# A change to a kernel

A Trainium2 kernel in raw Bass. Each change is traced through the code before it is run; then its result is given, and at the end why.

## The inputs

From the reference program:

~~~python
kernel_name = 'mk_early_fusion_d1_tok_img768_r4_4321bd'
~~~

The reference program's inputs, by name, type and shape:

~~~text
x: float32 [4, 3, 64, 64]
txt: float32 [4, 128, 192]
L0_tok_conv_w: float32 [192, 3, 4, 4]
L0_tok_conv_b: float32 [192]
L0_tok_k_w: float32 [96, 192]
L0_tok_k_b: float32 [96]
L0_tok_v_w: float32 [96, 192]
L0_tok_v_b: float32 [96]
L0_tok_q_w: float32 [96, 192]
L0_tok_q_b: float32 [96]
L0_tok_proj_w: float32 [192, 96]
L0_tok_proj_b: float32 [192]
L0_attn_Wqkv: float32 [192, 576]
L0_attn_bqkv: float32 [576]
L0_attn_Wb1: float32 [192, 128]
L0_attn_Wb2: float32 [128, 60]
L0_attn_temperature: float32 [1]
L0_attn_Wproj: float32 [192, 192]
L0_attn_bproj: float32 [192]
L0_attn_ln_w: float32 [192]
L0_attn_ln_b: float32 [192]
L0_attn_mn_w: float32 [16]
L0_attn_mn_b: float32 [16]
L0_ffn_router_w: float32 [8, 192]
L0_ffn_w1: float32 [8, 512, 192]
L0_ffn_w2: float32 [8, 192, 512]
~~~

## The kernel

This version passes the check below. Parts that the changes do not touch are left out, as marked.

~~~python
from contextlib import ExitStack
from math import log, prod
import concourse.bass as bass
from concourse import mybir
ALU = mybir.AluOpType
ACT = mybir.ActivationFunctionType
F32 = mybir.dt.float32
F16 = mybir.dt.float16
BF16 = mybir.dt.bfloat16
I32 = mybir.dt.int32
U32 = mybir.dt.uint32
AX_X = mybir.AxisListType.X
P = 128
B = 4
NI = 256
D = 192
DC = D // 2
KD = 96
NP1 = 3 * 4 * 4 + 1
CT = 3
T = B * CT
IT = NI // P
H = 12
DH = D // H
SLOT = 4 * DH
# ... lines 26 to 29 left out
FS = 4.0
HIDDEN = -1e30
VE = DH + 1
R = 128
# ... lines 34 to 54 left out
EPS = 1e-5
# ... lines 56 to 58 left out
def build(nc, A, x2_dram, y_dram, out):
    with ExitStack() as ctx:
        def sb(name, shape, dt=F32):
            return ctx.enter_context(nc.sbuf_tensor(name, shape, dt))
        def sem(name):
            return ctx.enter_context(nc.semaphore(name))
        bank = [ctx.enter_context(nc.psum_tensor(f"bank{i}", [P, 512], F32)) for i in range(8)]
        def parts_of(name, *shapes):
            sizes = [prod(s[1:]) for s in shapes]
            whole = places.setdefault(name, sb(name, [P, max_words[name]]) if name not in places else None)
            views, at_ = [], 0
            for shape, n in zip(shapes, sizes):
                view = whole[0:shape[0], at_:at_ + n]
                names = "abc"[:len(shape) - 1]
                if len(names) > 1:
                    view = view.rearrange("p (" + " ".join(names) + ") -> p " + " ".join(names), **dict(zip(names, shape[1:])))
                views.append(view)
                at_ += n
# ... lines 77 to 86 stand in the diff
        (x2,) = parts_of("second_place", (P, 2, CT * D))
        x2 = x2.rearrange("p b (c d) -> p b c d", d=D)
        xn, eb, th, g1, g1T, xs = parts_of("third_place", (P, 2, D), (P, 2, 2 * D), (P, 2, R), (P, 2, R), (P, 2, P), (P, 2 * D))
        xs = xs.bitcast(F16).rearrange("p (b n) -> p b n", b=2)
        osq, keep, ls, ex, pb, tmp, selsum, tot, inc, sel2 = parts_of(
            "third_place", (P, 2, H * DH), (P, E, T), (P, T, E), (P, T, E), (P, T, E), (P, T, E), (P, T, E), (P, E, T), (P, E, T), (P, 2 * T * E))
        osq = osq.rearrange("p v (h e) -> p v h e", e=DH)
        sel2 = sel2.rearrange("p (k t e) -> p k t e", k=2, e=E)
        wv, pjb = parts_of("fourth_place", (NP1, D), (1, D))
        (passed,) = parts_of("fourth_place", (1, NSP, E))
        ident = sb("ident", [P, P])
        ident16 = sb("ident16", [P, P], F16)
        ident_b = sb("ident_b", [P, P], BF16)
        hidden = sb("hidden", [P, P], BF16)
        before = sb("before", [P, P])
        ones = sb("ones", [P, P])
        headmask = sb("headmask", [P, G, HG, VE])
# ... lines 104 to 109 left out
        cwb = sb("cwb", [DC, 2, NP1])
# ... lines 111 to 114 left out
        wq = at_half[:].rearrange("p v i g l -> p (v i g l)").bitcast(F32)[:, 0:2 * (3 * D + R + E)].rearrange("p (c n) -> p c n", c=2)
# ... lines 116 to 125 left out
        w_half = sb("w_half", [P, 2, 2, 3 * D + R + E], F16)
        lnw = sb("lnw", [P, 2])
        lnb = sb("lnb", [P, 2])
        wb2 = sb("wb2", [R, 4 * H])
        wp = sb("wp", [DC + 1, 2, D + E])
        mnw = sb("mnw", [DC, 1])
        mnb = sb("mnb", [DC, 1])
        bp = sb("bp", [DC + 1, D])
# ... lines 134 to 137 left out
        nwt = sb("nwt", [P, 6, CT * H])
# ... lines 139 to 142 left out
        qk = sb("qk", [P, T, 2 * H, 4, DH], F16)
# ... lines 144 to 148 left out
        wpT = [v[:].rearrange("p t h -> p (t h)")[0:DC, 0:2 * (DC + 1)].rearrange("p (k n) -> p k n", k=2) for v in (ga, gb)]
        v32 = sb("v32", [P, T * H, DH])
        vg = sb("vg", [P, T * H, 2, VE], F16)
        state = sb("state", [P, G * HG * VE])
        st_half = sb("st_half", [P, 2, 2, G * HG * VE], F16)
        den_sq = sb("den_sq", [P, 2, CT * H])
        den_eps = sb("den_eps", [P, 1])
        vmean = sb("vmean", [P, 2, H])
        oT = sb("oT", [DC + 1, CT, 2, P])
        xr = sb("xr", [P, 2 * CT, 2 * D], F16)
        wr = sb("wr", [DC, 2, E])
# ... lines 160 to 223 left out
        s_step = sem("step")
# ... lines 225 to 265 left out
        s_gated = sem("gated")
        s_vhigh_ready = sem("vhigh_ready")
        s_vg_ready = sem("vg_ready")
        s_t0_full = sem("t0_full")
        s_t0_free = sem("t0_free")
        s_t1_full = sem("t1_full")
        s_t1_free = sem("t1_free")
        s_at_mm = sem("at_mm")
        s_athigh_ready = sem("athigh_ready")
        s_atlow_ready = sem("atlow_ready")
        s_state_mm = sem("state_mm")
        s_state32 = sem("state32")
        s_sthigh_ready = sem("sthigh_ready")
        s_state_ready = sem("state_ready")
# ... lines 280 to 285 stand in the diff
        s_x2_ready = sem("x2_ready")
        s_last_oT_mm = sem("last_oT_mm")
        s_last_oT = sem("last_oT")
        s_last_proj = sem("last_proj")
        s_pair_proj = sem("pair_proj")
        s_r2_ready = sem("r2_ready")
        s_xhi_ready = sem("xhi_ready")
        s_xlo_ready = sem("xlo_ready")
        s_x2_stored = [sem(f"x2_stored{i}") for i in range(2)]
        s_w_loaded = [sem(f"w_loaded{i}") for i in range(2 * T // CT)]
        s_w_high = sem("w_high")
        s_w_low = sem("w_low")
        s_iota_ready = sem("iota_ready")
        s_ls_ready = sem("ls_ready")
# ... lines 300 to 331 left out
        PT = T - CT
# ... lines 333 to 339 left out
        use0, use1 = turns(4, PT), turns(5, PT - 2)
# ... lines 341 to 354 left out
        def twice(t, n):
            return eb[:, t % 2, n * D:(n + 1) * D].rearrange("p (h e) -> p h e", e=DH).unsqueeze(2).broadcast_to([P, H, 2, DH])
# ... lines 357 to 361 left out
        num = bank[6][:, 0:H * VE].rearrange("p (h e) -> p h e", e=VE)
        yt = [v[:, 0:T * D].rearrange("p (t d) -> p t d", t=T) for v in (v32[:].rearrange("p t e -> p (t e)"), late)]
        block = ctx.enter_context(nc.Block())
        @block.sync
        def _(sp):
# ... lines 367 to 382 left out
            for dst, src_ in ((wq[:, :, 0:3 * D + R], A["wq"]), (lnw[:], A["lnw"]), (lnb[:], A["lnb"]), (bq, A["bqkv"]),
                             (wb2[:], A["wb2"]), (wp[0:DC, :, 0:D], A["wp"]), (mnw[:], A["mnw"]), (mnb[:], A["mnb"]),
                             (bp[DC:DC + 1, :], A["bproj"]), (temp[:], A["temp"]), (wr[:], A["wr"])):
# ... lines 386 to 413 left out
        def _(pool):
# ... lines 415 to 419 left out
            pool.memset(ident[:], 0.0).then_inc(s_pool_step, 1)
# ... lines 421 to 425 left out
            pool.memset(ln_fs[:], log(FS)).then_inc(s_pool_step, 1)
            step[0] = 7
            pool.wait_ge(s_pool_step, 7)
            for m in (ident, ident16, ident_b):
# ... lines 430 to 435 left out
            link(pool.affine_select(out=headmask[:], in_=headmask[:], compare_op=ALU.is_ge, fill=0.0, base=0,
                                    pattern=[[0, G], [-SLOT, HG], [0, VE]], channel_multiplier=1))
            pool.affine_select(out=headmask[:], in_=headmask[:], compare_op=ALU.is_ge, fill=0.0, base=SLOT - 1,
                               pattern=[[0, G], [SLOT, HG], [0, VE]], channel_multiplier=-1).then_inc(s_const_ready, 1)
# ... lines 440 to 459 left out
            def gated_values(b):
                w = slice(b * CT * H, (b + 1) * CT * H)
                g_ = gate1[:].rearrange("p t h -> p (t h)")[:, w]
                pool.tensor_tensor(v32[:, w, :], v32[:, w, :], g_.unsqueeze(2).broadcast_to([P, CT * H, DH]), ALU.mult).then_inc(s_gated, 1)
            def values_low(b):
                w = slice(b * CT * H, (b + 1) * CT * H)
                pool.wait_ge(s_vhigh_ready, b + 1)
                pool.tensor_tensor(vg[:, w, 1, 0:DH], v32[:, w, :], vg[:, w, 0, 0:DH], ALU.subtract).then_inc(s_vg_ready, 1)
            def rows_low(b):
                pool.wait_ge(s_xhi_ready, 2 * (b + 1))
                xrow, xf = xr[:, b % 2 * CT:(b % 2 + 1) * CT, :], x2[:, b % 2, :, :]
                pool.tensor_tensor(xrow[:, :, P:2 * P], xf[:, :, 0:P], xrow[:, :, 0:P], ALU.subtract).then_inc(s_xlo_ready, 1)
                pool.tensor_tensor(xrow[:, :, P + D:2 * D], xf[:, :, P:D], xrow[:, :, 2 * P:P + D], ALU.subtract).then_inc(s_xlo_ready, 1)
# ... lines 473 to 481 stand in the diff
            for t in range(1, T):
                if t < B:
                    pool.wait_ge(s_at_mm, 2 * t + 1)
                    gated_values(t)
# ... lines 486 to 491 stand in the diff
                    normed_heads(t // CT - 1)
                if t - 2 in rows_at:
                    pool.wait_ge(s_at_mm, 2 * t + 1)
                    rows_low(rows_at[t - 2])
            for b in range(1, B):
                rows_low(b)
            def gather(i):
                if i >= 4:
                    pool.wait_ge(s_xe_mm, i - 3)
                pool.indirect_dma_start(xg[:, i % 4, :], None, x2_dram, bass.IndirectOffsetOnAxis(ap=tok_row[:, i:i + 1], axis=0),
                                        bounds_check=NTOK - 1, oob_is_err=False).then_inc(s_gathered[i % 4], 16)
            def scatter(i):
                pool.wait_ge(s_y_ready, i + 1)
# ... lines 505 to 519 left out
        def _(pe):
# ... lines 521 to 557 left out
            def prob_t(b):
# ... lines 559 to 564 left out
                for n in range(IT):
                    for j in range(IT):
                        mm = pe.transpose(bank[2 + b % 2][:, j * NI + n * P:j * NI + (n + 1) * P], prob[:, b % 2, n, j * P:(j + 1) * P], ident[:])
# ... lines 568 to 588 left out
            for j in range(2):
                pe.matmul(bank[7][:, D:D + E], ones[0:DC, :], wr[:, j, :], start=(j == 0), stop=(j == 1))
# ... lines 591 to 595 left out
            for c in range(2):
                mm = pe.matmul(bank[7][DC:DC + 1, 0:D], mnb[:, 0:1], wp[0:DC, c, 0:D], start=(c == 0), stop=(c == 1))
# ... lines 598 to 607 left out
            for j in range(2):
                rows = DC + j
                for k in range(2):
                    c0 = (2 * j + k) * (DC + 1)
                    mm = pe.transpose(bank[7][0:DC, c0:c0 + rows], wp[0:rows, j, k * DC:(k + 1) * DC], ident[0:rows, 0:rows])
# ... lines 613 to 615 left out
            for j in range(2):
                rows = DC + j
# ... lines 618 to 630 left out
            def projected(out_, t, c0, c1):
                x_, w = xT[:, t % 2], w_half[:, :, :, c0:c1]
# ... lines 633 to 648 left out
            def values_hidden(t):
# ... lines 650 to 652 left out
                projected(bank[4 + t % 2][:, 0:D + R + E], t, 2 * D, 3 * D + R + E).then_inc(s_vb_mm, 1)
            def hidden_t(t):
# ... lines 655 to 657 left out
                pe.transpose(bank[6][:, 0:P], g1[:, t % 2, :], ident[:]).then_inc(s_gT_mm, 1)
# ... lines 659 to 690 left out
            def masked_scores(t, half):
# ... lines 692 to 697 left out
                for i in range(HG):
                    pe.matmul(bank[2 + 2 * half + i][:, 0:GB * P].rearrange("p (g l) -> p g l", g=GB), ident_b[:], hidden[:].unsqueeze(1).broadcast_to([P, GB, P]),
# ... lines 700 to 709 left out
            def state_step(t):
                b, c = divmod(t, CT)
                pe.wait_ge(s_vg_ready, b + 1)
                if t == 0:
                    pe.wait_ge(s_pr_ready, T)
                else:
                    pe.wait_ge(s_state32, b * 2 + c)
                for g in range(G):
                    for v in range(2):
                        mm = pe.matmul(bank[7][:, g * HG * VE:(g + 1) * HG * VE],
                                       qk[:, t, H + g * HG:H + (g + 1) * HG].rearrange("p h s e -> p (h s e)"),
                                       vg[:, t * H + g * HG:t * H + (g + 1) * HG, v, :],
                                       start=(c == 0 and g == 0 and v == 0), stop=(c == 1 and g == G - 1 and v == 1), skip_group_check=True)
                mm.then_inc(s_state_mm, 1)
            def state_numerators(t):
                b, c = divmod(t, CT)
                if t == 0:
                    pe.wait_ge(s_gT_ready, T)
                else:
                    pe.wait_ge(s_o_ready, t)
                if c:
                    pe.wait_ge(s_state_ready, 2 * b + c)
                    for g in range(G):
                        w = slice(g * HG * VE, (g + 1) * HG * VE)
                        for v in range(2):
                            mm = pe.matmul(num[:, g * HG:(g + 1) * HG, :], qT[:, t % 2, g * P:(g + 1) * P], st_half[:, (t - 1) % 2, v, w],
                                           start=(g == 0 and v == 0), stop=False, skip_group_check=True)
                    mm.then_inc(s_stnum_mm, 1)
            def numerators(t, half):
                c = t % CT
                for n in (2 * half, 2 * half + 1):
                    i, g0 = n % 2, n // 2 * GB
                    pe.wait_ge(s_atlow_ready, 4 * t + n + 1)
                    for g in range(g0, g0 + GB):
                        hh = g * HG + i
                        for a_, v in ((0, 0), (0, 1), (1, 0)):
                            mm = pe.matmul(num[:, hh, :], at_half[:, a_, i, g, :], vg[:, t * H + hh, v, :],
                                           start=(c == 0 and n == 0 and g == 0 and a_ == 0 and v == 0), stop=(n == 3 and g == G - 1 and a_ == 1), skip_group_check=True)
                    mm.then_inc(s_num_mm, 1)
            def outputs_t(t):
                b, c = divmod(t, CT)
                pe.wait_ge(s_t0_free, use0["o", t])
# ... lines 752 to 758 stand in the diff
                pe.wait_ge(s_t1_free, use1["o", t])
                if t == 0:
                    pe.wait_ge(s_wpr_ready, 2)
                for j in range(2):
                    mm = pe.matmul(bank[1][:, 0:D + E], oT[0:DC + j, t % 2, j, :], wp[0:DC + j, j, :], start=(j == 0), stop=(j == 1))
                mm.then_inc(s_t1_full, 1)
            masked_scores(0, 0)
            masked_scores(0, 1)
            heads_t(1)
            state_step(0)
            state_numerators(0)
            for t in range(T + 1):
                if t < T:
# ... lines 772 to 776 left out
                if t < T:
                    numerators(t, 1)
                if t + 1 < T:
                    masked_scores(t + 1, 1)
                if 0 <= t - 4 < PT:
                    outputs_t(t - 4)
                if 0 <= t - 5 < PT - 2:
                    project(t - 5)
                if t + 1 < T:
                    if (t + 1) % CT < 2:
                        state_step(t + 1)
                    state_numerators(t + 1)
            def last_outputs_t(i):
                mm = None
# ... lines 791 to 797 stand in the diff
                for j in range(2):
                    mm = pe.matmul(place, rows[0:DC + j, j, :], wp[0:DC + j, j, :], start=(j == 0), stop=(j == 1))
                return mm
            def column(bk, n):
                return bank[bk][:, n * (D + E):(n + 1) * (D + E)]
            pe.wait_ge(s_atlow_ready, 4 * T)
            pe.wait_ge(s_t0_free, use0["o", PT - 1] + 1)
            project_to(column(5, 0), oT[:, (PT - 2) % 2])
            project_to(column(5, 1), oT[:, (PT - 1) % 2]).then_inc(s_pair_proj, 1)
            pe.wait_ge(s_ohat_ready, B)
            last_outputs_t(0)
            last_outputs_t(1).then_inc(s_last_oT_mm, 1)
            pe.wait_ge(s_last_oT, 1)
            project_to(column(4, 0), oT[:, 0])
            project_to(column(4, 1), oT[:, 1]).then_inc(s_last_proj, 1)
            pe.wait_ge(s_ohat_ready, B + 1)
# ... lines 814 to 910 left out
        def _(act):
            def weights_high(n):
                w, high, _low = staged(n)
                act.wait_ge(s_w_loaded[n], 16 * (2 if jobs[n][0] == "w1b" else 1))
                act.activation(high, w, ACT.Copy, scale=WS).then_inc(s_w_high, 1)
            for dst, src_ in ((wq[0:DC, 0, 3 * D + R:], A["wr"][:, 0, :]), (wq[DC:P, 0, 3 * D + R:], A["wr"][0:P - DC, 1, :]),
                              (wq[0:D - P, 1, 3 * D + R:], A["wr"][P - DC:DC, 1, :]), (wq[D - P:P, 1, 3 * D + R:], A["wr"][P - DC:DC, 1, :])):
                act.dma_start(dst, src_).then_inc(s_wr_loaded, 16)
            act.wait_ge(s_setup_mm, 2)
            act.activation(wv, bank[2][0:NP1, 0:D], ACT.Copy).then_inc(s_wv_ready, 1)
            for i in range(2):
                act.wait_ge(s_g_mm, i + 1)
                act.activation(gsb[:, i * 512:(i + 1) * 512], bank[7][0:NP1, :], ACT.Copy).then_inc(s_g_ready, 1)
# ... lines 924 to 927 left out
            for i in range(B):
                act.wait_ge(s_vp_mm, i + 1)
                act.activation(vs[:, i * IT:(i + 1) * IT, :].rearrange("p a d -> p (a d)"), bank[5 + i % 2][:, 0:IT * D], ACT.Copy).then_inc(s_vp_ready, 1)
# ... lines 931 to 938 left out
            def himg(b):
                act.wait_ge(s_himg_mm, b + 1)
                act.wait_ge(s_rinv_ready, b + 1)
                for n in range(IT):
                    i = b * IT + n
                    act.activation(h[:, b * CT + n, :], bank[5 + b % 2][:, n * D:(n + 1) * D], ACT.Copy, scale=rinv[:, i:i + 1]).then_inc(s_himg_ready, 1)
# ... lines 945 to 947 left out
            for b in range(B):
# ... lines 949 to 951 left out
                if b == 1:
                    act.wait_ge(s_wq_ready, 5)
                    act.activation(w_half[:, 0, :, :], wq, ACT.Copy).then_inc(s_wqhigh_ready, 1)
                    act.wait_ge(s_bq_ready, 1)
                    act.activation(bias_half[:, 0, :], bq, ACT.Copy).then_inc(s_wqhigh_ready, 1)
            act.wait_ge(s_wpT_mm, 2)
            for j in range(2):
                act.activation(wpT[j][:, :, 0:DC + j], bank[7][0:DC, 2 * j * (DC + 1):2 * (j + 1) * (DC + 1)].rearrange("p (k n) -> p k n", k=2)[:, :, 0:DC + j],
                               ACT.Copy).then_inc(s_wpT_ready, 1)
            act.wait_ge(s_wpr_mm, 1)
            for j in range(2):
                act.activation(wp[0:DC + j, j, D:D + E], bank[7][0:DC + j, 400 + j * E:400 + (j + 1) * E], ACT.Copy).then_inc(s_wpr_ready, 1)
            def x_high(t):
# ... lines 965 to 967 left out
                act.activation(xs[:, t % 2, 0:P], xn[:, t % 2, 0:P], ACT.Copy).then_inc(s_xhigh_ready, 1)
                act.activation(xs[:, t % 2, 2 * P:P + D], xn[:, t % 2, P:D], ACT.Copy).then_inc(s_xhigh_ready, 1)
            x_high(0)
            x_high(1)
            for t in range(T + 2):
                if t < T:
# ... lines 974 to 977 left out
                    act.activation(eb[:, t % 2, :], bank[2 + t % 2][:, 0:2 * D], ACT.Exp, bias=ln_fs[:, 0:1], scale=1.0 / FS).then_inc(s_exp_ready, 1)
# ... lines 979 to 983 left out
                    act.activation(th[:, t % 2, :], bank[4 + t % 2][:, D:D + R], ACT.Tanh, scale=sh[:, t:t + 1]).then_inc(s_tanh_ready, 1)
                    act.activation(v32[:, t * H:(t + 1) * H, :], bank[4 + t % 2][:, 0:D].rearrange("p (h e) -> p h e", e=DH), ACT.Copy,
                                   scale=1.0 / VS).then_inc(s_v_ready, 1)
                if 1 <= t <= T:
# ... lines 988 to 990 left out
                    act.activation(g1T[:, (t - 1) % 2, :], bank[6][:, 0:P], ACT.Copy).then_inc(s_gT_ready, 1)
                if t >= 2:
                    act.wait_ge(s_pr_mm, t - 1)
                    act.activation(pr[:, t - 2, :], bank[7][:, 0:4 * H], ACT.Copy, scale=sh[:, t - 2:t - 1]).then_inc(s_pr_ready, 1)
                if t < T:
# ... lines 996 to 998 left out
                    for n in range(2):
                        act.activation(half_of(t, n, 0), twice(t, n), ACT.Copy).then_inc(s_fhigh_ready, 1)
            def heads_t(t):
# ... lines 1002 to 1006 left out
                act.activation(qT[:, t % 2, :], bank[0][:, 0:G * P // 2].bitcast(F16), ACT.Copy).then_inc(s_t0_free, 1)
                act.wait_ge(s_t1_full, use1["tr", t] + 1)
                act.activation(kT[:, t % 2, :], bank[1][:, 0:G * P // 2].bitcast(F16), ACT.Copy).then_inc(s_t1_free, 1)
# ... lines 1010 to 1025 left out
            def values_high(b):
                act.wait_ge(s_gated, b + 1)
                act.activation(vg[:, b * CT * H:(b + 1) * CT * H, 0, 0:DH], v32[:, b * CT * H:(b + 1) * CT * H, :], ACT.Copy).then_inc(s_vhigh_ready, 1)
            def rows_high(b):
                act.wait_ge(s_r2_ready, (1, 2, 2, 3)[b])
                if b >= 2:
                    act.wait_ge(s_xlo_ready, 2 * (b - 1))
                for t in range(b * CT, (b + 1) * CT):
                    act.activation(x2[:, b % 2, t % CT, :], h[:, t, :], ACT.Identity, bias=nwt[:, 4, t:t + 1], scale=r2[:, t:t + 1]).then_inc(s_x2_ready, 1)
                act.wait_ge(s_x2_ready, (b + 1) * CT)
                if b >= 2:
                    act.wait_ge(s_x2_stored[b % 2], 16)
                xrow, xf = xr[:, b % 2 * CT:(b % 2 + 1) * CT, :], x2[:, b % 2, :, :]
                act.activation(xrow[:, :, 0:P], xf[:, :, 0:P], ACT.Copy).then_inc(s_xhi_ready, 1)
                act.activation(xrow[:, :, 2 * P:P + D], xf[:, :, P:D], ACT.Copy).then_inc(s_xhi_ready, 1)
            def head_outputs(t):
                b, c = divmod(t, CT)
# ... lines 1043 to 1048 stand in the diff
            def state_high(t):
                act.wait_ge(s_state32, st_count(t) + 1)
                act.activation(st_half[:, t % 2, 0, :], state[:], ACT.Copy).then_inc(s_sthigh_ready, 1)
            values_high(0)
            heads_t(1)
            state_high(0)
            for t in range(T + 1):
                if t + 1 < T:
                    scores_high(t + 1, 0)
                    scores_high(t + 1, 1)
                if t + 2 < T:
                    heads_t(t + 2)
                if t < T:
                    head_outputs(t)
# ... lines 1063 to 1065 left out
                if 0 <= t - 4 < PT:
                    act.wait_ge(s_t0_full, use0["o", t - 4] + 1)
                    act.activation(oT[0:DC, (t - 4) % 2, :, :].rearrange("p c n -> p (c n)"), bank[0][0:DC, 0:2 * P], ACT.Copy).then_inc(s_t0_free, 1)
# ... lines 1069 to 1077 left out
            for i, w in ((0, 4 * P), (1, 2 * P)):
                act.wait_ge(s_last_oT_mm, i + 1)
                act.activation(oT[0:DC, 2 * i:2 * i + w // (2 * P), :, :].rearrange("p b c n -> p (b c n)"), bank[2 + i][0:DC, 0:w], ACT.Copy).then_inc(s_last_oT, 1)
# ... lines 1081 to 1085 left out
            act.activation(xg.rearrange("p k (a n) -> p (k a) n", n=P), ident16[:].unsqueeze(1).broadcast_to([P, 4 * 2 * D // P, P]), ACT.Copy, scale=0.0).then_inc(s_xg_clear, 1)
            act.wait_ge(s_cole_ready, 1)
            act.activation(colb[:, :, 0, :], cole, ACT.Copy, scale=row1[:, 0:1]).then_inc(s_colb_ready, 1)
# ... lines 1089 to 1095 left out
            def high_t(i, k, first=False):
# ... lines 1097 to 1099 left out
                act.activation(actT[:, k, 0, :], bank[6][:, 0:FI // 2].bitcast(F16), ACT.Copy).then_inc(s_actT_high, 1)
# ... lines 1101 to 1110 left out
            for b in range(B):
                act.wait_ge(s_y_loaded[0][b], 16)
                for t in range(b * CT, (b + 1) * CT):
                    act.activation(yt[0][:, t, :], yt[0][:, t, :], ACT.Copy, scale=gate[:, 0, t:t + 1]).then_inc(s_first_scaled, 1)
        @block.vector
        def _(dve):
            step = [0]
            def link(ins):
                step[0] += 1
                ins.then_inc(s_step, 1)
                dve.wait_ge(s_step, step[0])
            def after(ins):
                step[0] += 1
                ins.then_inc(s_step, 1)
                return step[0]
            def rsqrt_steps(y, a, w, ready=None, sq=None):
                sq = nwt[:, 5, 0:w] if sq is None else sq
                yi = y.bitcast(I32)
                n = after(dve.tensor_scalar(yi, a.bitcast(I32), 1, None, ALU.logical_shift_right))
                yield
                dve.wait_ge(s_step, n)
                n = after(dve.tensor_scalar(yi, yi, -1.0, RSQRT_MAGIC, ALU.mult, ALU.add))
                for i in range(3):
                    yield
                    dve.wait_ge(s_step, n)
                    n = after(dve.tensor_tensor(sq, y, y, ALU.mult))
                    yield
                    dve.wait_ge(s_step, n)
                    n = after(dve.scalar_tensor_tensor(out=sq, in0=sq, scalar=-0.5, in1=a, op0=ALU.mult, op1=ALU.mult))
                    yield
                    dve.wait_ge(s_step, n)
# ... lines 1142 to 1144 left out
                    n = after(dve.scalar_tensor_tensor(out=y, in0=sq, scalar=1.5, in1=y, op0=ALU.add, op1=ALU.mult))
                yield
                dve.wait_ge(s_step, n)
            dve.memset(ones[:], 1.0).then_inc(s_ones_ready, 1)
            dve.memset(w_half[D - P:D - P + 2, 1, 1, 3 * D:3 * D + R + E], 0.0).then_inc(s_ones_ready, 1)
            dve.memset(xT[D - P:D - P + 2, :, 3, :], 1.0).then_inc(s_ones_ready, 1)
            dve.memset(oT[DC:DC + 1, :, :, :], 1.0).then_inc(s_ones_ready, 1)
            link(dve.memset(vg[:, :, 0, DH:VE], 1.0))
            link(dve.memset(vg[:, :, 1, DH:VE], 0.0))
            link(dve.memset(den_eps[:], EPS ** 0.5 * 1e-6 * FS ** 2))
# ... lines 1155 to 1158 left out
            def weights_low(n, halves=(0, 1)):
                dve.wait_ge(s_w_high, n + 1)
                for half in halves:
                    w, high, low = staged(n, half)
                    ins = dve.scalar_tensor_tensor(out=low, in0=w, scalar=WS, in1=high, op0=ALU.mult, op1=ALU.subtract)
# ... lines 1164 to 1173 left out
            def centred(values, mean, ready):
                heads = values.rearrange("p (h e) -> p h e", e=DH)
                link(dve.tensor_reduce(mean, heads, AX_X, ALU.add))
                dve.scalar_tensor_tensor(out=heads, in0=mean.unsqueeze(2).broadcast_to([values.shape[0], H, DH]), scalar=-1.0 / DH,
                                         in1=heads, op0=ALU.mult, op1=ALU.add).then_inc(ready, 1)
            def biases():
# ... lines 1180 to 1182 left out
                dve.tensor_tensor(wp[DC:DC + 1, 1, 0:D], bank[7][DC:DC + 1, 0:D], bp[DC:DC + 1, :], ALU.add).then_inc(s_wp_ready, 1)
                n = after(dve.tensor_tensor(bq[:, 0:512], bank[4][0:1, 0:512], bq[:, 0:512], ALU.add))
                n = after(dve.tensor_tensor(bq[:, 512:3 * D], bank[7][0:1, 0:3 * D - 512], bq[:, 512:3 * D], ALU.add))
                dve.wait_ge(s_step, n)
                for w, scale in ((slice(0, 2 * D), FS), (slice(2 * D, 3 * D), VS)):
                    n = after(dve.tensor_scalar(bq[:, w], bq[:, w], scale, None, ALU.mult))
                n = after(dve.tensor_scalar(htemp[:], temp[:], 0.1, 2.0, ALU.max, ALU.min))
                dve.wait_ge(s_step, n)
                centred(bq[:, 2 * D:3 * D], vmean[0:1, 0, :], s_bq_ready)
                dve.wait_ge(s_wr_loaded, 16 * 4)
                sums = bank[7][:, D:D + E].unsqueeze(1).broadcast_to([P, 2, E])
                wrows = wq[:, :, 3 * D + R:]
                n = after(dve.scalar_tensor_tensor(out=wrows, in0=sums, scalar=-1.0 / D, in1=wrows, op0=ALU.mult, op1=ALU.add))
                dve.scalar_tensor_tensor(out=wr[:], in0=sums[0:DC], scalar=-1.0 / D, in1=wr[:], op0=ALU.mult, op1=ALU.add).then_inc(s_wr_ready, 1)
                dve.wait_ge(s_step, n)
                dve.tensor_scalar(wrows, wrows, RS, None, ALU.mult).then_inc(s_wq_ready, 1)
                n = after(dve.tensor_scalar(htemp[:], htemp[:], 0.5, None, ALU.mult))
            def weight_scales():
                for c in range(2):
                    n = after(dve.tensor_scalar(wq[:, c, 2 * D:3 * D], wq[:, c, 2 * D:3 * D], lnw[:, c:c + 1], VS, ALU.mult, ALU.mult))
                    dve.tensor_scalar(wq[:, c, 0:2 * D], wq[:, c, 0:2 * D], lnw[:, c:c + 1], FS, ALU.mult, ALU.mult).then_inc(s_wq_ready, 1)
                    dve.tensor_scalar(wp[0:DC, c, 0:D], wp[0:DC, c, 0:D], mnw[:, 0:1], None, ALU.mult).then_inc(s_wp_ready, 1)
                    dve.wait_ge(s_step, n)
# ... lines 1206 to 1209 left out
            def two_norms(t0, t1):
                n = t1 - t0
                a, r = nwt[:, 0, 0:2 * n], nwt[:, 1, 0:2 * n]
                link(dve.tensor_scalar(a[:, 0:n], mv[:, t0:t1, 1], EPS, None, ALU.add))
                link(dve.scalar_tensor_tensor(out=a[:, n:2 * n], in0=a[:, 0:n], scalar=EPS, in1=mv[:, t0:t1, 1], op0=ALU.mult, op1=ALU.add))
# ... lines 1215 to 1272 left out
            for t in range(T):
# ... lines 1274 to 1278 left out
                link(dve.tensor_scalar(eb[:, t % 2, :], eb[:, t % 2, :], FS, None, ALU.min))
# ... lines 1280 to 1283 left out
                dve.tensor_scalar(raw[:, t, :], bank[4 + t % 2][:, D + R:D + R + E], std[:, t:t + 1], 1.0 / RS, ALU.mult, ALU.mult)
                if t >= 2:
                    dve.wait_ge(s_gT_mm, t - 1)
                dve.scalar_tensor_tensor(out=g1[:, t % 2, :], in0=th[:, t % 2, :], scalar=1.0, in1=bank[4 + t % 2][:, D:D + R],
# ... lines 1288 to 1310 left out
            dve.wait_ge(s_gate_tanh, 2)
            link(dve.tensor_scalar(gate1[:], gate1[:], 0.5, 1.5, ALU.mult, ALU.add))
            first = slice(0, CT * H)
            dve.tensor_tensor(v32[:, first, :], v32[:, first, :], gate1[:].rearrange("p t h -> p (t h)")[:, first].unsqueeze(2).broadcast_to([P, CT * H, DH]),
                              ALU.mult).then_inc(s_gated, 1)
            def second_norm(b0, b1):
                ts = slice(b0 * CT, b1 * CT)
                n_ = (b1 - b0) * CT
                va, r, nm = nwt[:, 2, 0:n_], r2[:, ts], nwt[:, 4, ts]
                n = after(dve.tensor_scalar(va, mv[:, ts, 1], EPS, None, ALU.add))
                yield
                dve.wait_ge(s_step, n)
                yield from rsqrt_steps(r, va, n_, sq=nwt[:, 2, T:T + n_])
# ... lines 1324 to 1336 stand in the diff
                if b < B - 1:
                    if b:
                        dve.wait_ge(s_ohat_ready, b)
                    for _ in rsqrt_steps(r, va, CT * H, s_rstd_ready):
                        yield
                    return
# ... lines 1343 to 1349 stand in the diff
                dve.tensor_tensor(hr[:, tt, :], bank[1][:, 0:D + E], hr[:, tt, :], ALU.add).then_inc(s_t1_free, 1)
                yield
                dve.wait_ge(s_t1_free, u + 1)
                n = after(dve.bn_stats(stat[:, tt, :], h[:, tt, :]))
                yield
                dve.wait_ge(s_step, n)
                n = after(dve.bn_aggr(mv[:, tt, :], stat[:, tt, :]))
                yield
                dve.wait_ge(s_step, n)
            def go_on(chain):
                next(chain, None)
            def finish(chain):
                for _ in chain:
                    pass
            def state_product(t):
# ... lines 1365 to 1368 left out
                dve.tensor_tensor(state[:], bank[7][:, 0:H * VE],
# ... lines 1370 to 1373 left out
            dve.tensor_tensor(vg[:, first, 1, 0:DH], v32[:, first, :], vg[:, first, 0, 0:DH], ALU.subtract).then_inc(s_vg_ready, 1)
# ... lines 1375 to 1378 left out
            def pair_sum():
                ts = slice(PT - 2, PT)
                dve.wait_ge(s_pair_proj, 1)
                n = after(dve.tensor_tensor(hr[:, ts, :], bank[5][:, 0:2 * (D + E)].rearrange("p (t d) -> p t d", t=2), hr[:, ts, :], ALU.add))
                yield
                dve.wait_ge(s_step, n)
                for t in range(PT - 2, PT):
                    n = after(dve.bn_stats(stat[:, t, :], h[:, t, :]))
                    yield
                dve.wait_ge(s_step, n)
                for t in range(PT - 2, PT):
                    n = after(dve.bn_aggr(mv[:, t, :], stat[:, t, :]))
                yield
                dve.wait_ge(s_step, n)
            chain = iter(())
            for t in range(T):
                if t and t % CT == 0:
                    chain = head_norm(t // CT - 1)
                if t in rows_at:
                    chain = second_norm(rows_at[t], rows_at[t] + 1)
                go_on(chain)
                if t + 1 < T:
                    for n in range(2):
                        scores_low(t + 1, n)
                        go_on(chain)
# ... lines 1404 to 1410 stand in the diff
                    if (t + 1) % CT < 2:
                        state_product(t + 1)
                        go_on(chain)
                    for n in range(2, 4):
                        scores_low(t + 1, n)
                        go_on(chain)
                if t >= 5:
# ... lines 1418 to 1423 stand in the diff
                    for k in range(WIN // 2):
                        n_const = after(dve.memset(pow8[:].rearrange("p (a k) -> p a k", a=2)[:, :, k], float(8 ** k)))
                    dve.wait_ge(s_step, n_const)
                    link(dve.memset(keep[:, :, 0:1], 0.0))
            def bt(v, n=E):
                return v.unsqueeze(2).broadcast_to([P, T, n])
            def be(v):
                return v.unsqueeze(1).broadcast_to([P, T, E])
            def pair_rows():
                yield from pair_sum()
                yield from second_norm(1, B - 1)
            head_var(T - 1)
            rows = pair_rows()
# ... lines 1437 to 1439 left out
            n_last = after(dve.tensor_tensor(hr[:, PT:T - 1, :], bank[4][:, 0:2 * width].rearrange("p (t d) -> p t d", t=2), hr[:, PT:T - 1, :], ALU.add))
            go_on(rows)
            dve.wait_ge(s_step, n_last)
            for t in range(PT, T - 1):
# ... lines 1444 to 1449 left out
            def first_of(eq, dst):
                n = after(dve.tensor_tensor(eq, eq, be(iota_e[:]), ALU.mult))
                yield
                dve.wait_ge(s_step, n)
                n = after(dve.tensor_reduce(mx, eq, AX_X, ALU.min))
                yield
                dve.wait_ge(s_step, n)
                n = after(dve.tensor_tensor(dst, be(iota_e[:]), bt(mx), ALU.is_equal))
                yield
                dve.wait_ge(s_step, n)
            def selection():
                n = after(dve.tensor_reduce(mx, raw, AX_X, ALU.max))
                yield
                dve.wait_ge(s_step, n)
                n = after(dve.tensor_tensor(ls, raw, bt(mx), ALU.subtract))
                yield
                dve.wait_ge(s_step, n)
                n = after(dve.tensor_scalar(tmp, ls, 0.0, None, ALU.is_equal))
                yield
                dve.wait_ge(s_step, n)
                yield from first_of(tmp, sel[:, 0, :, :])
                n = after(dve.scalar_tensor_tensor(out=pb, in0=sel[:, 0, :, :], scalar=-1e30, in1=ls, op0=ALU.mult, op1=ALU.add))
                yield
                dve.wait_ge(s_step, n)
                n = after(dve.tensor_reduce(mx, pb, AX_X, ALU.max))
                yield
                dve.wait_ge(s_step, n)
                n = after(dve.tensor_tensor(tmp, pb, bt(mx), ALU.is_equal))
                yield
                dve.wait_ge(s_step, n)
                yield from first_of(tmp, sel[:, 1, :, :])
                dve.tensor_tensor(selsum, sel[:, 0, :, :], sel[:, 1, :, :], ALU.add).then_inc(s_sel_ready, 1)
            def last_rows():
                n = after(dve.bn_stats(stat[:, T - 1, :], h[:, T - 1, :]))
                yield
                dve.wait_ge(s_step, n)
                for t in range(PT, T):
                    n = after(dve.bn_aggr(mv[:, t, :], stat[:, t, :]))
                yield
                dve.wait_ge(s_step, n)
                yield from second_norm(B - 1, B)
# ... lines 1491 to 1498 left out
            n_tiles = after(dve.tensor_scalar(cnti[:], inc[:, :, T - 1], float(P - 1), None, ALU.add))
            n_before = after(dve.tensor_tensor(tot, inc, tot, ALU.subtract))
            dve.wait_ge(s_step, n_tiles)
            n_tiles = after(dve.tensor_scalar(cnti[:], cnti[:], 7, None, ALU.logical_shift_right))
            dve.wait_ge(s_step, n_before)
            n_before = after(dve.tensor_tensor(tmp, bank[0][:, 0:T * E].rearrange("p (t e) -> p t e", e=E), tot.rearrange("p e t -> p t e"), ALU.add))
            dve.wait_ge(s_step, n_tiles)
# ... lines 1506 to 1510 left out
            link(dve.tensor_tensor(sel2, sel[:], tmp.unsqueeze(1).broadcast_to(both), ALU.mult))
# ... lines 1512 to 1517 left out
            dve.tensor_tensor(cole, iota_p[:, 0:NSP].unsqueeze(1).broadcast_to([P, 2 * T, NSP]),
                              slotf[:, 0, :].unsqueeze(2).broadcast_to([P, 2 * T, NSP]), ALU.is_equal).then_inc(s_cole_ready, 1)
            for n in range(2 * T // E):
                dve.tensor_tensor(cola[:, n * E:(n + 1) * E, :], iota_p16[:].unsqueeze(1).broadcast_to([P, E, P]),
                                  slotf[:, 1, n * E:(n + 1) * E].unsqueeze(2).broadcast_to([P, E, P]), ALU.is_equal).then_inc(s_onehot_ready, 1)
                if n == 0:
                    dve.wait_ge(s_cole_ready, 1)
                    dve.tensor_tensor(colb[:, :, 1, :], cole, choice1[:].unsqueeze(2).broadcast_to([P, 2 * T, NSP]), ALU.mult).then_inc(s_colb_ready, 1)
            link(dve.tensor_tensor(passed, cnt[0:1, 1, :].unsqueeze(1).broadcast_to([1, NSP, E]),
                                   iota_p[0:1, 0:NSP].unsqueeze(2).broadcast_to([1, NSP, E]), ALU.is_le))
# ... lines 1528 to 1538 left out
            for n, i in enumerate(WINDOWS):
                ins = dve.tensor_tensor(packf[:, n, :], expf[:, i:i + WIN], pow8[:], ALU.mult)
# ... lines 1541 to 1615 left out
def kernel(**inputs):
# ... lines 1617 to 1621 left out
    two = lambda w: np.ascontiguousarray(w.reshape(2, DC, -1).transpose(1, 0, 2))
# ... lines 1623 to 1626 left out
    wb2 = a["L0_attn_Wb2"].reshape(R, H, 5)
    lay = {
# ... lines 1629 to 1642 left out
        "mnw": np.tile(a["L0_attn_mn_w"], DC // DH)[:, None],
        "mnb": np.tile(a["L0_attn_mn_b"], DC // DH)[:, None],
        "bproj": a["L0_attn_bproj"][None],
        "temp": np.broadcast_to(a["L0_attn_temperature"][None], (P, 1)),
# ... lines 1647 to 1660 left out
~~~

## The check

Each version is built for the chip and then run in the instruction-level simulator with its race detector on. The run must end, and the outputs must be finite and agree with the reference within bounds. A version can fail by a data race, a semaphore race, a deadlock, NaN or inf, wrong values, a read of memory that it has not written, or a refusal by the build. The simulator fills memory that was never written with NaN and refuses most reads of bytes that still belong to an earlier tile. The race detector takes semaphore waits and drains, with what follows from them, as order. Queue order serves between TensorE's matmuls and transposes, except in the row-tile case below; on another engine it does not order a compute instruction's write after an earlier compute instruction's read, whatever the distance. It also counts as data races, when nothing orders them, two engines on one PSUM bank and 32-partition quadrant, reads included; two matmuls from different row tiles of one tiling mode into one bank and quadrant; and two Pool instructions in which different Q7 cores both read or both write the same 16 partitions, the cores being counted from each operand's start partition. A wait on an engine's compute instruction covers its earlier compute instructions. Most reads of SBUF or PSUM bytes last written under another tensor's name are refused, padding included.

## Change 1, to the kernel above

~~~diff
--- before.py
+++ after.py
@@ -77,10 +77,11 @@
             assert at_ <= max_words[name]
             return views
         places = {}
-        max_words = {"first_place": 2 * CT * D, "second_place": 2 * CT * D, "fourth_place": 2 * D, "third_place": 2 * (D + 2 * D + 3 * R + D)}
+        max_words = {"first_place": 2 * CT * H * VE, "second_place": 2 * CT * D, "fourth_place": 2 * D, "third_place": 2 * (D + 2 * D + 3 * R + D)}
         wtok, btok, pjt = parts_of("first_place", (DC, 2, 3 * KD), (1, 3 * KD), (KD, D))
-        (o,) = parts_of("first_place", (P, 2, CT * H * DH))
-        o = o.rearrange("p b (h e) -> p b h e", e=DH)
+        (o_den,) = parts_of("first_place", (P, 2, CT * H * VE))
+        o_den = o_den.rearrange("p b (h e) -> p b h e", e=VE)
+        o = o_den[:, :, :, 0:DH]
         (bias_half,) = parts_of("first_place", (1, 3 * D))
         bias_half = bias_half.bitcast(F16).rearrange("p (v n) -> p v n", v=2)
         bq, pr = parts_of("second_place", (1, 3 * D), (P, T, 4 * H))
@@ -280,6 +281,7 @@
         s_stnum_mm = sem("stnum_mm")
         s_num_mm = sem("num_mm")
         s_o_ready = sem("o_ready")
+        s_osq_ready = sem("osq_ready")
         s_var_ready = sem("var_ready")
         s_ohat_ready = sem("ohat_ready")
         s_rstd_ready = sem("rstd_ready")
@@ -473,9 +475,16 @@
             def state_low(t):
                 pool.wait_ge(s_sthigh_ready, st_count(t) + 1)
                 pool.tensor_tensor(st_half[:, t % 2, 1, :], state[:], st_half[:, t % 2, 0, :], ALU.subtract).then_inc(s_state_ready, 1)
+            def squares(t):
+                b, c = divmod(t, CT)
+                pool.wait_ge(s_o_ready, t + 1)
+                if t >= 2:
+                    pool.wait_ge(s_var_ready, t - 1)
+                ot = o[:, b % 2, c * H:(c + 1) * H, :]
+                pool.tensor_tensor(osq[:, t % 2], ot, ot, ALU.mult).then_inc(s_osq_ready, 1)
             def normed_heads(b):
                 pool.wait_ge(s_rstd_ready, b + 1)
-                pool.tensor_tensor(o[:, b % 2], o[:, b % 2], nwt[:, 1, :].unsqueeze(2).broadcast_to([P, CT * H, DH]), ALU.mult).then_inc(s_ohat_ready, 1)
+                pool.tensor_tensor(v32[:, b * CT * H:(b + 1) * CT * H, :], o[:, b % 2], nwt[:, 1, :].unsqueeze(2).broadcast_to([P, CT * H, DH]), ALU.mult).then_inc(s_ohat_ready, 1)
             pool.wait_ge(s_gated, 1)
             pool.wait_ge(s_vg_ready, 1)
             state_low(0)
@@ -486,6 +495,8 @@
                 if t % CT == 2 and t // CT + 1 < B:
                     pool.wait_ge(s_at_mm, 2 * t + 1)
                     values_low(t // CT + 1)
+                if t <= PT:
+                    squares(t - 1)
                 if t % CT < 2:
                     state_low(t)
                 if t % CT == 0:
@@ -752,7 +763,7 @@
                 pe.wait_ge(s_ohat_ready, b + 1)
                 for j in range(2):
                     mm = pe.transpose(bank[0][0:DC, j * P:(j + 1) * P],
-                                      o[:, b % 2, c * H:(c + 1) * H, :].rearrange("p h e -> p (h e)")[:, j * DC:(j + 1) * DC], ident[:])
+                                      v32[:, t * H:(t + 1) * H, :].rearrange("p h e -> p (h e)")[:, j * DC:(j + 1) * DC], ident[:])
                 mm.then_inc(s_t0_full, 1)
             def project(t):
                 pe.wait_ge(s_t0_free, use0["o", t] + 1)
@@ -791,7 +802,7 @@
                 for j in range(2):
                     c0 = i % 2 * 2 * P + j * P
                     mm = pe.transpose(bank[2 + i // 2][0:DC, c0:c0 + P],
-                                      o[:, (B - 1) % 2, i * H:(i + 1) * H, :].rearrange("p h e -> p (h e)")[:, j * DC:(j + 1) * DC], ident[:])
+                                      v32[:, (PT + i) * H:(PT + i + 1) * H, :].rearrange("p h e -> p (h e)")[:, j * DC:(j + 1) * DC], ident[:])
                 return mm
             def project_to(place, rows):
                 mm = None
@@ -1043,6 +1054,9 @@
                 act.wait_ge(s_num_mm, 4 * (t + 1))
                 if t >= 2:
                     act.wait_ge(s_var_ready, t - 1)
+                if b < B - 1:
+                    act.activation(o_den[:, b % 2, c * H:(c + 1) * H, :], num, ACT.Copy).then_inc(s_o_ready, 1)
+                    return
                 act.activation(osq[:, t % 2], num[:, :, 0:DH], ACT.Square)
                 act.activation(o[:, b % 2, c * H:(c + 1) * H, :], num[:, :, 0:DH], ACT.Copy)
                 act.activation(den_sq[:, b % 2, c * H:(c + 1) * H], num[:, :, DH], ACT.Square, bias=den_eps[:, 0:1], scale=EPS ** 0.5).then_inc(s_o_ready, 1)
@@ -1324,13 +1338,25 @@
                 dve.scalar_tensor_tensor(out=nm, in0=mv[:, ts, 0], scalar=-1.0, in1=r, op0=ALU.mult, op1=ALU.mult).then_inc(s_r2_ready, 1)
             def head_var(t):
                 b, c = divmod(t, CT)
-                dve.wait_ge(s_o_ready, t + 1)
+                if b < B - 1:
+                    dve.wait_ge(s_osq_ready, t + 1)
+                else:
+                    dve.wait_ge(s_o_ready, t + 1)
                 dve.tensor_reduce(nwt[:, 3 * (b % 2), c * H:(c + 1) * H], osq[:, t % 2], AX_X, ALU.add).then_inc(s_var_ready, 1)
             def head_norm(b, c0=0, c1=CT):
                 w = slice(c0 * H, c1 * H)
                 ob = o[:, b % 2, w, :]
                 va, r = nwt[:, 3 * (b % 2), w], nwt[:, 1, w]
                 dve.wait_ge(s_var_ready, b * CT + c1)
+                if b < B - 1:
+                    dve.wait_ge(s_o_ready, (b + 1) * CT)
+                    den = den_sq[:, b % 2, :]
+                    n = after(dve.tensor_scalar(den, o_den[:, b % 2, :, DH], EPS ** 0.5, EPS ** 0.5 * 1e-6 * FS ** 2, ALU.mult, ALU.add))
+                    yield
+                    dve.wait_ge(s_step, n)
+                    n = after(dve.tensor_tensor(den, den, den, ALU.mult))
+                    yield
+                    dve.wait_ge(s_step, n)
                 n = after(dve.scalar_tensor_tensor(out=va, in0=va, scalar=1.0 / DH, in1=den_sq[:, b % 2, w], op0=ALU.mult, op1=ALU.add))
                 yield
                 dve.wait_ge(s_step, n)
@@ -1343,7 +1369,7 @@
                 if c0 == 0:
                     dve.wait_ge(s_ohat_ready, b)
                 yield from rsqrt_steps(r, va, (c1 - c0) * H)
-                dve.tensor_tensor(ob, ob, r.unsqueeze(2).broadcast_to([P, (c1 - c0) * H, DH]), ALU.mult).then_inc(s_ohat_ready, 1)
+                dve.tensor_tensor(v32[:, (b * CT + c0) * H:(b * CT + c1) * H, :], ob, r.unsqueeze(2).broadcast_to([P, (c1 - c0) * H, DH]), ALU.mult).then_inc(s_ohat_ready, 1)
             def tile_sum(tt):
                 u = use1["o", tt]
                 dve.wait_ge(s_t1_full, u + 1)
@@ -1404,7 +1430,8 @@
                 if t in low_at:
                     weights_low(low_at[t])
                 if t + 1 < T:
-                    head_var(t)
+                    if t >= PT:
+                        head_var(t)
                     if t == T - 2:
                         chain = head_norm(B - 1, 0, CT - 1)
                     go_on(chain)
@@ -1418,6 +1445,8 @@
                     together(tile_sum(t - 5), chain)
                 if t != T - 2:
                     finish(chain)
+                if t < PT:
+                    head_var(t)
                 if t == 1:
                     dve.memset(keep, 1.0)
                     dve.wait_ge(s_iota_ready, 5)
~~~

### Trace

1. The diff, in order.
- `first_place` grows from 1152 to 1224 words. `o_den` is [P,2,36,17] and `o` is its first 16 columns.
- `s_osq_ready` is new.
- Pool gains `squares(t)`: it reads `o`, writes `osq[:, t % 2]`, and runs for t = 0..8.
- `normed_heads` now writes `v32`, batch b, instead of `o`.
- `outputs_t` and `last_outputs_t` transpose from `v32`.
- For b < 3, `head_outputs` is one ACT copy of all 17 columns of `num`.
- `head_var` waits on `s_osq_ready` for b < 3.
- `head_norm` builds `den_sq` on DVE for b < 3; for b = 3 its product goes to `v32`.
- `head_var(t)` moves to the end of the DVE trip for t < 9.

2. Shapes. T = 12, CT = 3, PT = 9, H = 12, DH = 16, VE = 17. 2·3·12·17 = 1224, equal to the new maximum. The older users take 576+288+192 = 1056 words and 576 words, and both fit. `num` is [P,12,17] and its target slice is [P,12,17]. `o[:, b % 2, c*H:(c+1)*H, :]` is [P,12,16], which matches `osq[:, t % 2]`. The growth is 288 bytes per partition, and no total can be formed from the printed lines.

3. Operand legality. `squares` and `normed_heads` on Pool touch only SBUF. ACT reads PSUM bank 6 and writes fp32 SBUF. The DVE den operations are SBUF only, with immediates. All Pool operands start at partition 0, so each core stays on its own 16 partitions.

4. Is the denominator the same value? Before: Square(EPS^0.5·den + den_eps), with den_eps = EPS^0.5·1e-6·FS². Now `tensor_scalar(... EPS ** 0.5, EPS ** 0.5 * 1e-6 * FS ** 2, mult, add)` followed by den·den. They are equal. Each step is followed by `dve.wait_ge(s_step, n)` before the next read, as a DVE read-after-write needs. Column DH comes from the ACT copy, and `wait_ge(s_o_ready, (b+1)*CT)` covers all three tiles of the batch.

5. Can ACT overwrite `o_den` while Pool or DVE still reads it? At t = 6, ACT writes slot 0, tile 0. Its old readers are squares(0), the den read of head_norm(0) and normed_heads(0). ACT waits `s_num_mm` ≥ 28, signalled by PE trip 6. In trip 4 PE ran outputs_t(0), which waited `s_ohat_ready` ≥ 1. That is normed_heads(0), which follows squares(0..2) on Pool and waited `s_rstd_ready` ≥ 1, after the den read. So all three are ordered. At t = 9, slot 1, PE trip 7 ran outputs_t(3) with ohat ≥ 2, before num_mm 40. The same chain orders den_sq slot 1, read by head_norm(1) and rewritten by ACT at t = 9. Column DH of slot 1 stays stale in batch 3, but only the b < B-1 branch reads it.

6. `osq` slots. squares(2) rewrites slot 0 after `s_var_ready` ≥ 1, which is head_var(0). squares(8) waits 7, which is head_var(6). Handover to ACT: t = 9 uses slot 1 and waits var_ready ≥ 8, which is head_var(7), itself behind squares(7). t = 10 uses slot 0 and waits ≥ 9, which is head_var(8), behind squares(8). Both write orders hold. `osq` covers words 0..383 of `third_place`, where `xn` lay. Pool's first write sits behind `s_o_ready` ≥ 1, hence behind the numerators and the projections that consumed the rows made from xn. `keep` starts at word 384 and is disjoint.

7. Who still uses `v32` when the normalised heads land? For batch b the readers of the gated values are values_high(b) on ACT and values_low(b) on Pool or, for b = 0, the DVE subtraction. Pool queue order does not order its write after its own read. However, values_low(b) increments `s_vg_ready`, PE state_step waits `s_vg_ready, b + 1`, then come num_mm, o_ready, osq_ready, var_ready and rstd_ready, which Pool waits for. values_high(b) precedes values_low through `s_vhigh_ready`. Batch 3 is written by DVE after `s_var_ready` and head_var's `s_o_ready` wait, the same chain. The batches occupy disjoint ranges of 36 heads.

8. PE reads. outputs_t(t) reads heads t·12..t·12+11 after ohat ≥ b+1. last_outputs_t(0) and (1) read tiles 9 and 10 after ohat ≥ 4: three Pool increments plus the first DVE one, which itself follows `dve.wait_ge(s_ohat_ready, b)` = 3. Tile 11 waits 5. The counts are unchanged. `yt[0]` reuses v32 for the expert outputs; those come from rows that derive from these projections, although the load's own wait is left out. Whether a left-out line places anything else in v32 is not shown.

9. Deadlock: DVE trip t ends with head_var(t), waiting for squares(t) in Pool trip t+1. What precedes that in Pool?
- Trip 1: gated_values(1), at_mm ≥ 3, from masked_scores(1,0), issued in the PE prologue or trip 0. Then squares(0) needs o_ready 1, after numerators(0).
- Trip 3: at_mm ≥ 7, from PE trip 2. Its numerators need scores_low(2), done in DVE trip 1. squares(2) then needs o_ready 3 and var_ready 1.
- Trip 4 follows normed_heads(0), needing rstd_ready 1. DVE trip 3 runs `finish(chain)` before head_var(3), so it is already given.
- Trip 8: at_mm ≥ 17 and vhigh ≥ 4, then squares(7). PE use of bank 1 may need tile_sum(2), which runs in DVE trip 7 before head_var(7).
- Trip 9: squares(8) precedes normed_heads(2); o_ready 9 needs ACT trip 8, whose var_ready wait is 7.

ACT's wait var_ready ≥ t-1 asks for head_var(t-2), two trips back. No printed wait closes a cycle.

10. The other new Pool delay: state_low(1) now sits behind squares(0), which needs o_ready 1. PE needs state_ready 2 only in state_numerators(2), after itself waiting o_ready 2. state_low(3) sits behind squares(2), o_ready 3, and state_numerators(4) waits for o_ready 4 anyway. rows_low sits at the end of a trip; `rows_at` is left out, but its rows need tile_sum(2) from DVE trip 7, so the Pool call falls at trip 10 or later, past every squares.

11. Order of head_var against the chains. head_norm(0) begins in trip 3 and needs var_ready 3, given at the end of trip 2. head_norm(2) in trip 9 needs 9, given at the end of trip 8. head_var(9) in trip 9 writes nwt row 3 while head_norm(2) uses row 0. head_var(9..11) take the `s_o_ready` branch, matching ACT's writes of osq. The counter stays in tile order, with a single incrementer.

12. Weighing. The riskiest new access is `normed_heads` writing `v32`, and then PE reading it. The vg_ready to o_ready to rstd_ready chain closes the first half, and `pe.wait_ge(s_ohat_ready, b + 1)` closes the second. What remains is an alias of v32 or a space limit in left-out lines, which nothing printed supports. The forecast is a pass.

Verdict before the run: it passes the check (chance of passing: 77 in 100).

### Result

The version passed the check.

## Why change 1 passed

A near version failed with a data race:

~~~text
PsumBankConflict: PSUM bank conflict (core 0): Activation READ(bank6) and the earlier DVE READ(bank6) both use PSUM bank 6, partitions 0-31, and nothing orders them: the earlier instruction is DVE instruction #232 and engine Activation is only synchronized with DVE instructions through #229.
[cut]
~~~

From that version to this one (the hunks that bear on the fault; 5 others are left out):

~~~diff
--- before.py
+++ after.py
@@ -78,8 +78,9 @@
             return views
         places = {}
-        max_words = {"first_place": 2 * CT * D, "second_place": 2 * CT * D, "fourth_place": 2 * D, "third_place": 2 * (D + 2 * D + 3 * R + D)}
+        max_words = {"first_place": 2 * CT * H * VE, "second_place": 2 * CT * D, "fourth_place": 2 * D, "third_place": 2 * (D + 2 * D + 3 * R + D)}
         wtok, btok, pjt = parts_of("first_place", (DC, 2, 3 * KD), (1, 3 * KD), (KD, D))
-        (o,) = parts_of("first_place", (P, 2, CT * H * DH))
-        o = o.rearrange("p b (h e) -> p b h e", e=DH)
+        (o_den,) = parts_of("first_place", (P, 2, CT * H * VE))
+        o_den = o_den.rearrange("p b (h e) -> p b h e", e=VE)
+        o = o_den[:, :, :, 0:DH]
         (bias_half,) = parts_of("first_place", (1, 3 * D))
         bias_half = bias_half.bitcast(F16).rearrange("p (v n) -> p v n", v=2)
@@ -282,5 +283,4 @@
         s_o_ready = sem("o_ready")
         s_osq_ready = sem("osq_ready")
-        s_den_ready = sem("den_ready")
         s_var_ready = sem("var_ready")
         s_ohat_ready = sem("ohat_ready")
@@ -739,5 +739,4 @@
                 else:
                     pe.wait_ge(s_o_ready, t)
-                    pe.wait_ge(s_den_ready, min(t, PT))
                 if c:
                     pe.wait_ge(s_state_ready, 2 * b + c)
@@ -1057,5 +1056,5 @@
                     act.wait_ge(s_var_ready, t - 1)
                 if b < B - 1:
-                    act.activation(o[:, b % 2, c * H:(c + 1) * H, :], num[:, :, 0:DH], ACT.Copy).then_inc(s_o_ready, 1)
+                    act.activation(o_den[:, b % 2, c * H:(c + 1) * H, :], num, ACT.Copy).then_inc(s_o_ready, 1)
                     return
                 act.activation(osq[:, t % 2], num[:, :, 0:DH], ACT.Square)
@@ -1345,8 +1344,4 @@
                     dve.wait_ge(s_o_ready, t + 1)
                 dve.tensor_reduce(nwt[:, 3 * (b % 2), c * H:(c + 1) * H], osq[:, t % 2], AX_X, ALU.add).then_inc(s_var_ready, 1)
-            def denominators(t):
-                b, c = divmod(t, CT)
-                dve.wait_ge(s_num_mm, 4 * (t + 1))
-                dve.tensor_scalar(den_sq[:, b % 2, c * H:(c + 1) * H], num[:, :, DH], EPS ** 0.5, EPS ** 0.5 * 1e-6 * FS ** 2, ALU.mult, ALU.add).then_inc(s_den_ready, 1)
             def head_norm(b, c0=0, c1=CT):
                 w = slice(c0 * H, c1 * H)
@@ -1355,6 +1350,10 @@
                 dve.wait_ge(s_var_ready, b * CT + c1)
                 if b < B - 1:
-                    dve.wait_ge(s_den_ready, (b + 1) * CT)
-                    n = after(dve.tensor_tensor(den_sq[:, b % 2, w], den_sq[:, b % 2, w], den_sq[:, b % 2, w], ALU.mult))
+                    dve.wait_ge(s_o_ready, (b + 1) * CT)
+                    den = den_sq[:, b % 2, :]
+                    n = after(dve.tensor_scalar(den, o_den[:, b % 2, :, DH], EPS ** 0.5, EPS ** 0.5 * 1e-6 * FS ** 2, ALU.mult, ALU.add))
+                    yield
+                    dve.wait_ge(s_step, n)
+                    n = after(dve.tensor_tensor(den, den, den, ALU.mult))
                     yield
                     dve.wait_ge(s_step, n)
@@ -1432,7 +1431,5 @@
                     weights_low(low_at[t])
                 if t + 1 < T:
-                    if t < PT:
-                        denominators(t)
-                    else:
+                    if t >= PT:
                         head_var(t)
                     if t == T - 2:
~~~

The weak point is PSUM bank 6, where `num` lives. The denominator column now reaches DVE without DVE reading that bank.

In this version ACT copies all 17 columns in one instruction: `act.activation(o_den[:, b % 2, c * H:(c + 1) * H, :], num, ACT.Copy).then_inc(s_o_ready, 1)`. DVE takes column `DH` from SBUF, after `dve.wait_ge(s_o_ready, (b + 1) * CT)`. For later tiles PE reopens the bank behind `pe.wait_ge(s_o_ready, t)`, so one ACT reader and that semaphore suffice.

The near version had `denominators(t)` on DVE read `num[:, :, DH]` after `dve.wait_ge(s_num_mm, 4 * (t + 1))`. ACT read `num[:, :, 0:DH]` behind the same count. PE's `s_den_ready` wait ordered later writes after the DVE read, but neither same-tile reader waited for the other. The message says exactly that: ACT READ against DVE READ, bank 6, with ACT synchronised only through #229 and not #232. The pair is likely `head_outputs(t)` against `denominators(t)` of one tile; the message names no source line.

The deciding rule is in the message and the Trainium skill's PSUM page: two engines may not access one bank and quadrant at once, reads against reads included, even at disjoint columns. On a chip the near version would risk the collision error and wrong reads (not run).

The trace in hindsight. The forecast was right. Step 3's "The DVE den operations are SBUF only" is the fact that separates this version from the failed one, though the trace never drew the bank 6 consequence or named `pe.wait_ge(s_o_ready, t)` as what guards the bank's reuse. Steps 5 and 7 closed the reuse of `o_den` and `v32`. Step 9 leaned on left-out lines for the placing of `masked_scores` and the bank 1 turns, and step 10 inferred `rows_at` from `tile_sum(2)` in DVE trip 7. The pass settles, for the simulator, the doubts about a left-out alias of `v32` and about space.

To carry over. When a change gives a second engine a column of a PSUM result, check whether both engines read the same bank and quadrant after the same matmul semaphore. Disjoint columns and read-only access do not make that safe, while one reader that copies everything to SBUF does.
